# A change to a kernel

A Trainium2 kernel in raw Bass. Each change is traced through the code before it is run; then its result is given, and at the end why.

## The inputs

From the reference program:

~~~python
kernel_name = 'mk_adj_preln_d1_adj_r2_5f6166'
_drawn_inputs = setup_inputs
def setup_inputs(seed: int=0):
    np.random.seed(seed)
    _w = jnp.asarray
    def _rec_inputs():
        import jax
        import jax.numpy as jnp
        _gk = jax.random.key(seed)
        x = 7.22e-05 + 1 * jax.random.normal(jax.random.fold_in(_gk, 1), (64, 128, 1024), jnp.float32)
        _a = jax.random.bernoulli(jax.random.fold_in(_gk, 2), 0.03125, (128, 128))
        _a = jnp.logical_or(_a, jnp.swapaxes(_a, -1, -2))
        _a = jnp.logical_or(_a, jnp.eye(128, dtype=bool))
        _af = _a.astype(jnp.float32)
        _af = _af * jax.random.uniform(jax.random.fold_in(_gk, 3), (128, 128), jnp.float32, 0.05, 0.27663)
        adj = _af
        return (x, adj)
    x, adj = _rec_inputs()
    def _L0_gnn_setup():
        import jax, jax.numpy as jnp
        import numpy as np
        N, B, T = (1024, 16, 128)
        key = jax.random.key(seed)
        k1, k2, k3, k4 = jax.random.split(key, 4)
        x = jax.random.normal(k1, (B, T, N), dtype=jnp.float32)
        weight = jax.random.normal(k2, (T, T), dtype=jnp.float32) * (1.0 / np.sqrt(T))
        bias = jax.random.normal(k3, (T,), dtype=jnp.float32) * 0.01
        u = jax.random.uniform(k4, (N * N, 2), dtype=jnp.float32, minval=1e-06, maxval=1.0 - 1e-06)
        gumbel = -jnp.log(-jnp.log(u))
        return {'x': x, 'weight': weight, 'bias': bias, 'gumbel': gumbel}
    _L0_gnn_all = _L0_gnn_setup()
    _L0_gnn_in = {k: v for k, v in _L0_gnn_all.items() if k in ('bias', 'gumbel')}
    del _L0_gnn_all
    return {'x': x, 'adj': adj, 'L0_gnn_bias': _L0_gnn_in['bias'], 'L0_gnn_gumbel': _L0_gnn_in['gumbel']}
def setup_inputs(seed=0):
    import zlib
    import numpy as np
    out = dict(_drawn_inputs(seed))
    spreads = {}
    factors = {'L0_gnn_bias': 6.683, 'L0_gnn_gumbel': 5.902}
    for name, (base, spread) in spreads.items():
        noise = np.random.default_rng([zlib.crc32(name.encode()), seed]).standard_normal(out[name].shape)
        drawn = base * np.exp(spread * noise) if base else spread * noise
        out[name] = jnp.asarray(drawn.astype(out[name].dtype))
    for name, factor in factors.items():
        out[name] = (out[name] * factor).astype(out[name].dtype)
    return out
~~~

## The kernel

This version passes the check below. Parts that the changes do not touch are left out, as marked.

~~~python
from contextlib import ExitStack
import concourse.bass as bass
from concourse import mybir
ALU = mybir.AluOpType
ACT = mybir.ActivationFunctionType
AX_X = mybir.AxisListType.X
F32 = mybir.dt.float32
F16 = mybir.dt.float16
BF16 = mybir.dt.bfloat16
P = 128
BODY1 = 16
KEPT = (0, 8)
KEEP_AFTER = (4, 15)
POOL_SUMS = (0, 3, 6, 8, 12)
VECTOR_SUMS = (10, 12, 14)
NORM_GROUPS = ((0, 2), (2, 2), (4, 4), (8, 4), (12, 2), (14, 2))
BODY = 8
RESIDENT = 0
GUMBEL_SLOTS = 7
GUMBEL_AFTER = (1, 5, 9, 13)
EPS = 1e-5
NORM_MIN = 1e-12
TINY = 1e-30
COMMON_SCALE = 0.125
W_SCALE = 1024.0
Y_SCALE = 256.0
A_SCALE = 2.0 ** 14
Q_MIN = 1e-6
def gnn_kernel(nc, x, adj, bias, gumbel, out):
    B, T, N = x.shape
    C = N // P
    H = 512
    TRIPS1, TRIPS = B // BODY1, B // BODY
    NG, HS = len(NORM_GROUPS), 8
    PAIRS = BODY // 2
    HC = C // 2
    NP, NT, NK = len(POOL_SUMS), BODY1 - len(POOL_SUMS), len(KEPT)
    TENSOR_SUMS = tuple(j for j in range(BODY1) if j not in POOL_SUMS)
# ... lines 39 to 41 left out
    with ExitStack() as ctx:
        def sb(name, shape, dt=F32):
            return ctx.enter_context(nc.sbuf_tensor(name, shape, dt))
        def sem(name):
            return ctx.enter_context(nc.semaphore(name))
# ... lines 47 to 54 left out
        ident = sb("ident", [P, P])
# ... lines 56 to 69 left out
        minus_one = sb("minus_one", [P, 4])
        neg_half = sb("neg_half", [P, C])
        neg_quarter = sb("neg_quarter", [P, C])
        rstd = sb("rstd", [P, B])
        nbias = sb("nbias", [P, B])
        norm2 = sb("norm2", [P, C])
        rnorm = sb("rnorm", [P, C])
        degree = sb("degree", [P, C])
        degree_min = sb("degree_min", [P, C])
        has_deg = sb("has_deg", [P, C])
        q_raw = sb("q_raw", [P, C])
        qf = sb("qf", [P, C])
        row_count = sb("row_count", [P, C])
        alone = sb("alone", [P, C])
        col2 = sb("col2", [P, 2])
        top = sb("top", [1, 2])
        top_b = sb("top_b", [P, 2])
        k0 = sb("k0", [P, 2])
        w_count = sb("w_count", [P, 2])
        q_top = sb("q_top", [P, 1])
        q_inv = sb("q_inv", [P, 1])
        kappa = sb("kappa", [P, 1])
        w_out = sb("w_out", [P, 1])
        w_abs = obuf[:, 2, 0:P]
        adjm = xring[:, 0:4, :].bitcast(BF16).rearrange("p a (b n) -> p (a b) n", b=2)
        nmask = xring[:, 4:8, :].bitcast(BF16).rearrange("p a (b n) -> p (a b) n", b=2)
        S, sq, xn = (hring[:, k, :] for k in (0, 1, 3))
        x1 = ([xring[:, k, :] for k in range(8)] + [ybuf[:, k, :] for k in range(7)] + [obuf[:, 0, :]])
        gum7 = a16[:, :, :, :, :].bitcast(F32).rearrange("p k m c n -> p (k m c n)").rearrange(
            "p (r n) -> p r n", r=GUMBEL_SLOTS)
        gum = [gum7[:, k, :] for k in range(GUMBEL_SLOTS)] + [
            obuf[:, 2:4, :].rearrange("p a n -> p (a n)")]
        g0, g1 = ([g.rearrange("p (d g) -> p g d", g=2)[:, k, :] for g in gum] for k in (0, 1))
        margin = g0
        h1 = [hring[:, k, :] for k in range(4)] + [zbuf[:, k, :] for k in (1, 2, 3)] + [obuf[:, 1, :]]
        acc = zbuf[:, 0, :]
        def tile16(half, mat, k, dt=F16):
            return a16[:, half, mat, 2 * k:2 * k + 2, :].bitcast(dt).rearrange("p c n -> p (c n)")
        masked = [tile16(e // 4, 5 + e // 2 % 2, e % 2) for e in range(C)]
        adjt = [tile16(e // 4, 1 + e // 2 % 2, e % 2, BF16) for e in range(C)]
        masked_t = [tile16(0, 0, k) for k in (0, 1)]
        square_t = [a16[:, 0, m, :, :].bitcast(F32).rearrange("p c n -> p (c n)") for m in (3, 4)]
        rows_hi, rows_lo = xring[:, 4:8, :], xring[:, 0:4, :]
        spare = hring[:, 3:5, :].rearrange("p a (b n) -> p (a b) n", b=2)
        x_first = {j: obuf[:, j, :] for j in (1, 2, 3)}
        z = zbuf[:, :, :].rearrange("p a (b n) -> p (a b) n", b=2)
        y16 = ybuf[:, :, :].bitcast(F16).rearrange("p a n -> p (a n)").rearrange(
            "p (q k u n) -> p q k u n", q=2, k=2, u=7)
        h32 = hring[:, 2, :]
        h16 = [hring[:, k, :].bitcast(F16).rearrange("p (k n) -> p k n", k=2) for k in (0, 1)]
        o = [[obuf[:, 2 * q + b, :] for b in (0, 1)] for q in (0, 1)]
        ps = ctx.enter_context(nc.psum_tensor("ps", [P, 8, H], F32))
        pair = [ps[:, 2 * k:2 * k + 2, :].rearrange("p a n -> p (a n)") for k in range(4)]
        ps_avg = pair[0]
        ps_xw1 = pair[1]
        ps_w = ps[:, 7, :]
        ps_norm = ps[:, 6, 0:C]
        ps_bc = pair[1]
        ps_sim = [pair[2], pair[0]]
        ps_sym = [pair[1], pair[3], pair[2], pair[0]]
        ps_com = [pair[1], pair[0]]
        ps_adjt = pair[2]
        ps_top = [ps[:, 6, :], ps[:, 0, :]]
        ps_q = pair[2]
        ps_a, ps_b, ps_d = ([ps[:, 3 * q + k, :] for q in (0, 1)] for k in range(3))
        ps_xw2 = pair[3]
        s_consts = sem("consts_loaded")
        s_x1 = [sem(f"x1_loaded{j}") for j in range(BODY1)]
        s_gum = [sem(f"gumbel_loaded{k}") for k in range(C)]
        s_x2 = [sem(f"x2_loaded{j}") for j in range(BODY)]
        s_store = [sem(f"stored{k}") for k in range(4)]
        s_ident = sem("ident_built")
        s_wabs = sem("w_abs_ready")
        s_wsum = sem("w_sums_ready")
        s_w = sem("w_unit_ready")
        s_wchain = sem("w_chain")
        s_bn = sem("bn_stats_done")
        s_bnseen = sem("bn_stats_seen")
        s_mom = sem("moments_ready")
        s_pchain = sem("pool_chain")
        s_norm = sem("norms_ready")
        s_h = sem("h_ready")
        s_hpe = sem("h_summed_by_tensor")
        s_hpool = sem("h_summed_by_pool")
        s_xw1 = sem("xw1_ready")
# ... lines 155 to 168 left out
        s_com = sem("common_ready")
        s_alone = sem("alone_ready")
        s_edge = sem("lonely_loops_dropped")
        s_adjtp = sem("adj_transposed")
        s_adjt = sem("adj_transposed_in_sbuf")
        s_m = sem("masked_count_ready")
        s_mt = sem("masked_count_transposed_ready")
        s_deg = sem("degree_ready")
        s_degmin = sem("degree_bounded")
        s_qraw = sem("q_raw_ready")
        s_q = sem("q_ready")
        s_qrow = sem("q_row_in_psum")
        s_colmax = sem("column_maxima_ready")
        s_topT = sem("maxima_transposed")
        s_top = sem("top_ready")
        s_topb = sem("top_broadcast")
        s_cnt = sem("top_count_read")
        s_k0 = sem("k0_ready")
        s_kap = sem("kappa_chain")
        s_wout = sem("w_out_ready")
        s_e = sem("root_ready")
        s_a32 = sem("a32_ready")
        s_t = sem("t_ready")
        s_t3 = sem("t3_ready")
        s_ahi = sem("a_high_ready")
        s_alo = sem("a_low_ready")
        s_xf = [sem(f"x_first_loaded{j}") for j in (1, 2, 3)]
        s_h32 = sem("h32_ready")
        s_hhi = sem("h_high_ready")
        s_hlo = sem("h_low_ready")
        s_xw2 = sem("xw2_ready")
        s_z = sem("z_ready")
        s_zs = sem("z_sums_ready")
        s_yhi = sem("y_high_ready")
        s_y = sem("y_ready")
        s_mm = sem("product_ready")
        s_v = sem("partial_sum_read")
        s_c = sem("block_read")
        s_out = sem("out_ready")
        block = ctx.enter_context(nc.Block())
        def norm_group(j):
            return [a + n > j for a, n in NORM_GROUPS].index(True)
        CHUNKS = [c + HC * k for c in range(HC) for k in (0, 1)]
        LO, HI = slice(0, H), slice(H, N)
        GROUPS = ((0, 2), (2, 1), (3, 2), (5, 2))
        MADE = (0, 3, 2, 4, 5, 1, 6)
# ... lines 215 to 222 left out
            def load1(i, j):
                sp.wait_ge(s_h, BODY1 * (i - 1) + j + 1)
                sp.dma_start(x1[j], x[BODY1 * i + j]).then_inc(s_x1[j], 16)
            def load_gumbel(c):
                sp.dma_start(gum[c], gumbel_rows[c]).then_inc(s_gum[c], 16)
# ... lines 228 to 246 left out
            def store_and_reload(i, j, more):
                sp.wait_ge(s_out, BODY * i + j + 1)
                sp.dma_start(out[BODY * i + j], o[j // 2 % 2][j % 2]).then_inc(s_store[j % 4], 16)
                if more:
                    sp.dma_start(xring[:, j, :], x[BODY * (i + 1) + j]).then_inc(s_x2[j], 16)
# ... lines 252 to 259 left out
        def _(pool):
            nc.gpsimd.memset(neg_half[:], -0.5).then_inc(s_pchain, 1)
            nc.gpsimd.memset(eps[:], EPS).then_inc(s_pchain, 1)
            nc.gpsimd.memset(minus_one[:], -1.0).then_inc(s_pchain, 1)
            nc.gpsimd.memset(acc, 0.0).then_inc(s_pchain, 1)
            nc.gpsimd.memset(ones[:], 1.0).then_inc(s_pchain, 1)
            nc.gpsimd.memset(neg_quarter[:], -0.25).then_inc(s_pchain, 1)
            pool.wait_ge(s_pchain, 6)
            nc.gpsimd.affine_select(out=ident[:], in_=ones[:], compare_op=ALU.is_equal, fill=0.0, base=0,
                                    pattern=[[-1, P]], channel_multiplier=1).then_inc(s_ident, 1)
            pool.wait_ge(s_ident, 1)
            nc.gpsimd.tensor_copy(ident16[:], ident[:]).then_inc(s_ident, 1)
            def norms(i, g):
                i, g = i + g // NG, g % NG
                a, n = NORM_GROUPS[g]
                done = 6 + 3 * (NG * i + g)
                pool.wait_ge(s_mom, BODY1 * i + a + n)
                nc.gpsimd.tensor_tensor(var_eps[:, 0:n], moments[:, a:a + n, 1], eps[:, 0:n],
                                        ALU.add).then_inc(s_pchain, 1)
                nc.gpsimd.tensor_tensor(neg_mean[:, 0:n], moments[:, a:a + n, 0], minus_one[:, 0:n],
                                        ALU.mult).then_inc(s_pchain, 1)
                pool.wait_ge(s_pchain, done + 2)
                r = rstd[:, bass.ds(BODY1 * i + a, n)]
                nc.gpsimd.tensor_tensor(r, var_eps[:, 0:n], neg_half[:, 0:n], ALU.pow).then_inc(s_pchain, 1)
                pool.wait_ge(s_pchain, done + 3)
                nc.gpsimd.tensor_tensor(nbias[:, bass.ds(BODY1 * i + a, n)], neg_mean[:, 0:n], r,
                                        ALU.mult).then_inc(s_norm, 1)
                pool.wait_ge(s_norm, NG * (i + 1) + g + 1)
            def add(i, j):
                k = POOL_SUMS.index(j)
                pool.wait_ge(s_h, BODY1 * i + j + 1)
                pool.wait_ge(s_hpool, NP * (i + 1) + k)
                nc.gpsimd.tensor_tensor(acc, acc, h1[j % HS], ALU.add).then_inc(s_hpool, 1)
            pool.sem_inc(s_hpool, NP)
            pool.sem_inc(s_norm, NG)
            def sums(i, more, except_for=()):
                for g, (a, n) in enumerate(NORM_GROUPS):
                    if more or g + 1 < NG:
                        norms(i, g + 1)
                    for j in range(a, a + n):
                        if j in POOL_SUMS and j not in except_for:
                            add(i, j)
            norms(0, 0)
            with pool.Fori(0, TRIPS1 - 1) as i:
                sums(i, True)
            sums(TRIPS1 - 1, False, VECTOR_SUMS)
            pool.wait_ge(s_n2s, 1)
            nc.gpsimd.tensor_tensor(rnorm[:], norm2[:], neg_half[:], ALU.pow).then_inc(s_rn, 1)
            def z_sums(r):
                pool.wait_ge(s_z, 2 * r + 2)
                pool.wait_ge(s_y, 4 * r + 4)
                nc.gpsimd.tensor_tensor(z[:, 4, :], z[:, 0, :], z[:, 3, :], ALU.add).then_inc(s_zs, 1)
                pool.wait_ge(s_zs, 4 * r + 1)
                nc.gpsimd.tensor_tensor(z[:, 5, :], z[:, 4, :], z[:, 1, :], ALU.subtract).then_inc(s_zs, 1)
                nc.gpsimd.tensor_tensor(z[:, 6, :], z[:, 1, :], z[:, 0, :], ALU.subtract).then_inc(s_zs, 1)
                pool.wait_ge(s_zs, 4 * r + 2)
                nc.gpsimd.tensor_tensor(z[:, 7, :], z[:, 2, :], z[:, 5, :], ALU.subtract).then_inc(s_zs, 1)
            def roots(n, a, b):
                pool.wait_ge(s_degmin, 2 * n + 2)
                nc.gpsimd.tensor_tensor(q_raw[:, a:b], degree_min[:, a:b], neg_quarter[:, a:b],
                                        ALU.pow).then_inc(s_qraw, 1)
            pool.wait_ge(s_cnt, 1)
            nc.gpsimd.tensor_tensor(k0[:, 1:2], k0[:, 0:1], neg_half[:, 0:1], ALU.pow).then_inc(s_k0, 1)
            z_sums(0)
            roots(0, 0, 6)
            z_sums(1)
            roots(1, 6, C)
            pool.wait_ge(s_a32, C)
            pool.wait_ge(s_t, 1)
            nc.gpsimd.tensor_tensor(rows_hi[:, :, HI], rows_lo[:, :, HI], rows_hi[:, :, HI],
                                    ALU.subtract).then_inc(s_t3, 1)
            with pool.Fori(2, TRIPS * PAIRS) as r:
                z_sums(r)
        @block.scalar
        def _(act):
            def relu1(i, j):
                act.wait_ge(s_norm, NG * (i + 1) + norm_group(j) + 1)
                last = (j + BODY1 - HS) % BODY1
                trip = i + 1 if j >= HS else i
                if last in POOL_SUMS:
                    act.wait_ge(s_hpool, NP * trip + POOL_SUMS.index(last) + 1)
                else:
                    act.wait_ge(s_hpe, NT * trip + TENSOR_SUMS.index(last) + 1)
                t = BODY1 * i + j
                nc.scalar.activation(h1[j % HS], x1[j], ACT.Relu, bias=nbias[:, bass.ds(t, 1)],
                                     scale=rstd[:, bass.ds(t, 1)]).then_inc(s_h, 1)
            def keep(n):
                act.wait_ge(s_xw1, n + 1)
                nc.scalar.activation(xw_res[:, bass.ds(n, 1), :].rearrange("p a n -> p (a n)"),
                                     ps_xw1, ACT.Copy).then_inc(s_xw1used, 1)
            act.wait_ge(s_wchain, 5)
            nc.scalar.activation(w_unit[:], w_inv[:], ACT.Copy).then_inc(s_w, 1)
            act.sem_inc(s_xw1used, 1)
            with act.Fori(0, TRIPS1) as i:
                for j in range(BODY1):
                    relu1(i, j)
                    if j in KEEP_AFTER:
                        keep(NK * i + KEEP_AFTER.index(j))
            for half, m in enumerate((LO, HI)):
                act.wait_ge(s_S, half + 1)
                nc.scalar.activation(sq[:, m], S[:, m], ACT.Square, scale=1.0 / B).then_inc(s_sq, 1)
            for c in range(0, C, 2):
                act.wait_ge(s_sym, c + 1)
                nc.scalar.activation(nmask[:, c, :], ps_sym[c % 4], ACT.Sign,
                                     accum_out=row_count[:, c:c + 1]).then_inc(s_mask[0], 1)
            def relu2(i, q, b):
# ... lines 366 to 380 left out
                bias, scale = nbias[:, bass.ds(t, 1)], rstd[:, bass.ds(t, 1)]
                nc.scalar.activation(h32, src, ACT.Relu, bias=bias, scale=scale).then_inc(s_h32, 1)
                nc.scalar.activation(h16[b][:, 0, :], src, ACT.Relu, bias=bias, scale=scale).then_inc(s_hhi, 1)
            def z_of(i, q, b):
                i, q = i + q // PAIRS, q % PAIRS
                j, r = 2 * q + b, PAIRS * i + q
                if b == 0:
                    act.wait_ge(s_y, 4 * r + 4)
                if j == RESIDENT:
                    src = xw_res[:, bass.ds(i, 1), :].rearrange("p a (m n) -> p (a m) n", m=2)
                else:
                    act.wait_ge(s_xw2, (BODY - 1) * i + j + 2)
                    src = ps_xw2.rearrange("p (m n) -> p m n", m=2)
                dst = z[:, 1:3, :] if b == 0 else z[:, 0:4:3, :]
                nc.scalar.activation(dst, src, ACT.Copy, scale=Y_SCALE / W_SCALE).then_inc(s_z, 1)
            def y_high(i, q, g):
                i, q = i + q // PAIRS, q % PAIRS
                r = PAIRS * i + q
                if g == 0:
                    act.wait_ge(s_z, 2 * r + 1)
                    act.wait_ge(s_mm, 7 * (r + 1))
                elif g == 1:
                    act.wait_ge(s_z, 2 * r + 2)
                else:
                    act.wait_ge(s_zs, 4 * r + 2 * g - 2)
                a, n = GROUPS[g]
                nc.scalar.activation(y16[:, q % 2, 0, a:a + n, :], z[:, a + 1:a + 1 + n, :],
                                     ACT.Copy).then_inc(s_yhi, 1)
            def partial(i, q, k):
                r = PAIRS * i + q
                if k == 0:
                    act.wait_ge(s_store[2 * (q % 2)], 16 * ((PAIRS // 2) * i + q // 2 + 1))
                    act.wait_ge(s_store[2 * (q % 2) + 1], 16 * ((PAIRS // 2) * i + q // 2 + 1))
                if k == 1:
                    act.wait_ge(s_c, 4 * r + 6)
                act.wait_ge(s_mm, 14 + 7 * r + (1, 2, 3)[k])
                dst = (o[q % 2][0][:, 0:H], p5[:], o[q % 2][0][:, H:N])[k]
                src = (ps_b, ps_d, ps_b)[k][q % 2]
                nc.scalar.activation(dst, src, ACT.Identity, bias=bias_sb[:, 0:1],
                                     scale=w_out[:, 0:1]).then_inc(s_v, 1)
            def act_pair(i, q, ahead1, ahead2):
                partial(i, q, 0)
# ... lines 423 to 437 left out
            def turned(e):
                act.wait_ge(s_adjtp, e + 1)
                nc.scalar.activation(adjt[e], ps_adjt, ACT.Copy).then_inc(s_adjt, 1)
            def degree_of(e):
                act.wait_ge(s_mt, e + 1)
                if e >= 2:
                    act.wait_ge(s_deg, e - 1)
                nc.scalar.activation(square_t[e % 2], masked_t[e % 2], ACT.Square,
                                     accum_out=degree[:, e:e + 1]).then_inc(s_deg, 1)
            relu2(0, 0, 1)
            z_of(0, 0, 0)
# ... lines 449 to 456 left out
            degree_of(1)
            relu2(0, 1, 1)
            turned(3)
            degree_of(2)
            y_high(0, 0, 2)
            turned(4)
            degree_of(3)
            y_high(0, 0, 3)
            turned(5)
            degree_of(4)
            z_of(0, 1, 0)
            y_high(0, 1, 0)
            turned(6)
            degree_of(5)
            z_of(0, 1, 1)
            y_high(0, 1, 1)
            turned(7)
            degree_of(6)
            degree_of(7)
            y_high(0, 1, 2)
            y_high(0, 1, 3)
            def square(rows, k, c):
                if k == 0 and c == 0:
                    act.wait_ge(s_kap, 3)
                act.wait_ge(s_e, HC * k + c + 1)
                nc.scalar.activation(rows[:, c, :], rows[:, c, :], ACT.Square,
                                     scale=kappa[:, 0:1]).then_inc(s_a32, 1)
            def high(mat, src):
                nc.scalar.activation(a16[:, 0, mat, :, :], src, ACT.Copy).then_inc(s_ahi, 1)
            for c in range(HC):
                square(rows_hi, 0, c)
            act.wait_ge(s_a32, HC)
            high(0, rows_hi[:, :, LO])
            square(rows_lo, 1, 0)
            square(rows_lo, 1, 1)
            act.wait_ge(s_t, 1)
            high(3, spare)
            square(rows_lo, 1, 2)
            square(rows_lo, 1, 3)
            act.wait_ge(s_a32, C)
            high(2, rows_lo[:, :, HI])
            act.wait_ge(s_t, 2)
            high(4, rows_hi[:, :, LO])
            act.wait_ge(s_t3, 1)
            high(5, rows_hi[:, :, HI])
            high(1, rows_lo[:, :, LO])
            act.wait_ge(s_wout, 1)
            partial(0, 0, 0)
# ... lines 505 to 518 left out
        def _(pe):
# ... lines 520 to 527 left out
            for m in range(2):
                nc.tensor.matmul(ps_avg[:, m * H:m * H + P], zeros[:], ones[:], start=True, stop=True,
                                 skip_group_check=True)
            def stay_awake(dst, n, start=True):
                for _ in range(n):
                    nc.tensor.matmul(dst, zeros[:], ones[:], start=start, stop=True, skip_group_check=True)
            def bcast(dst, col, half):
                for c in range(half * HC, (half + 1) * HC):
                    mm = nc.tensor.matmul(dst[:, c * P:(c + 1) * P], col[:, c:c + 1].broadcast_to([P, P]), ident[:],
                                          start=True, stop=True, skip_group_check=True)
                return mm
            pe.wait_ge(s_w, 1)
            def sums(i, except_for=()):
                for j in range(BODY1):
                    h = h1[j % HS]
                    if j in KEPT:
                        pe.wait_ge(s_h, BODY1 * i + j + 1)
                        pe.wait_ge(s_xw1used, NK * i + KEPT.index(j) + 1)
                        for c in range(C):
                            mm = nc.tensor.matmul(ps_xw1[:, c * P:(c + 1) * P], h[:, c * P:(c + 1) * P], w_unit[:],
                                                  start=True, stop=True, skip_group_check=True)
                        mm.then_inc(s_xw1, 1)
                    if j in TENSOR_SUMS and j not in except_for:
                        pe.wait_ge(s_h, BODY1 * i + j + 1)
                        for m in (LO, HI):
                            mm = nc.tensor.matmul(ps_avg[:, m], ident[:], h[:, m], start=False, stop=True,
                                                  skip_group_check=True)
                        mm.then_inc(s_hpe, 1)
            with pe.Fori(0, TRIPS1 - 1) as i:
                sums(i)
            sums(TRIPS1 - 1, VECTOR_SUMS)
            stay_awake(ps[:, 6, 2 * P:3 * P], 12)
            for c in range(C):
                pe.wait_ge(s_sq, c // HC + 1)
                mm = nc.tensor.matmul(ps_norm[:, c:c + 1], sq[:, c * P:(c + 1) * P], ones[:, 0:1],
                                      start=True, stop=True, skip_group_check=True)
            mm.then_inc(s_n2, 1)
            stay_awake(ps[:, 7, 2 * P:3 * P], 7)
            pe.wait_ge(s_rn, 1)
            for half in (0, 1):
                bcast(ps_bc, rnorm, half).then_inc(s_bc, 1)
            for c in range(C):
                if c >= 2:
                    pe.wait_ge(s_adj, c - 1)
                for m in range(2):
                    if c == 0:
                        pe.wait_ge(s_xn, m + 1)
                    mm = nc.tensor.matmul(ps_sim[c % 2][:, m * H:(m + 1) * H], xn[:, c * P:(c + 1) * P],
                                          xn[:, m * H:(m + 1) * H], start=True, stop=True)
                mm.then_inc(s_sim, 1)
            def sym_start(c):
                for m in (LO, HI):
                    nc.tensor.matmul(ps_sym[c % 4][:, m], ident16[:], adjm[:, c, m], start=True, stop=False,
                                     skip_group_check=True)
                nc.tensor.matmul(ps_sym[c % 4][:, c * P:(c + 1) * P], ident16[:], ident16[:],
                                 start=False, stop=False, skip_group_check=True)
            def sym_part(c, k):
                return nc.tensor.matmul(ps_sym[c % 4][:, k * P:(k + 1) * P], adjm[:, k, c * P:(c + 1) * P], ident16[:],
                                        start=False, stop=True, skip_group_check=True)
            for k in range(C):
# ... lines 588 to 593 left out
                if k >= 1:
                    for c in (0, 1):
                        mm = sym_part(c, k)
                        if k == C - 1:
                            mm.then_inc(s_sym, 1)
            for c in range(2, C):
                if c >= 4:
                    pe.wait_ge(s_mask[c % 2], c // 2 - 1)
                sym_start(c)
                for k in range(C):
                    mm = sym_part(c, k)
                mm.then_inc(s_sym, 1)
            def turn(n):
                pe.wait_ge(s_colmax, n + 1)
                nc.tensor.transpose(ps_top[n][0:1, 0:P], col2[:, n:n + 1], ident[:]).then_inc(s_topT, 1)
            def spread(n):
                pe.wait_ge(s_top, n + 1)
                nc.tensor.matmul(ps_top[n][:, P:P + 1], ones[0:1, :], top[:, n:n + 1], start=True, stop=True,
                                 skip_group_check=True).then_inc(s_topb, 1)
            def turn_adj(e):
                if e == 0:
                    pe.wait_ge(s_edge, C)
                pe.wait_ge(s_adjt, e)
                c = CHUNKS[e]
                for k in range(C):
                    mm = nc.tensor.matmul(ps_adjt[:, k * P:(k + 1) * P], adjm[:, k, c * P:(c + 1) * P], ident16[:],
                                          start=True, stop=True, skip_group_check=True)
                mm.then_inc(s_adjtp, 1)
            def xw_of(i, q, b):
                i, q = i + q // PAIRS, q % PAIRS
# ... lines 624 to 631 left out
                for c in range(C):
                    for hk, wk in ((0, 0), (0, 1), (1, 0)):
                        mm = nc.tensor.matmul(ps_xw2[:, c * P:(c + 1) * P], h16[b][:, hk, c * P:(c + 1) * P],
                                              w16[:, wk, :], start=(hk == wk == 0), stop=(hk == 1),
                                              skip_group_check=True)
                mm.then_inc(s_xw2, 1)
            pe.wait_ge(s_mask[0], 3)
            pe.wait_ge(s_mask[1], 3)
            for e, c in enumerate(CHUNKS):
# ... lines 641 to 643 left out
                for k in range(C):
                    if e == 0:
                        for n in {c % 2, k % 2}:
                            pe.wait_ge(s_mask[n], max(c, k) // 2 + 1)
                    if e >= 1 and k == HC:
                        turn_adj(e)
                    for m in range(2):
                        mm = nc.tensor.matmul(ps_com[e % 2][:, m * H:(m + 1) * H], nmask[:, k, c * P:(c + 1) * P],
                                              nmask[:, k, m * H:(m + 1) * H], start=(k == 0), stop=(k == C - 1),
                                              skip_group_check=True)
                mm.then_inc(s_com, 1)
                if e == 0:
                    turn(0)
                    turn_adj(0)
                if e == 1:
                    spread(0)
                    xw_of(0, 0, 1)
                if e == 3:
                    xw_of(0, 1, 0)
                if e == 6:
                    xw_of(0, 1, 1)
            pe.wait_ge(s_m, C)
            turn(1)
            pe.wait_ge(s_adjt, C)
            for half in (0, 1):
                for c in range(half * HC, (half + 1) * HC):
                    e = CHUNKS.index(c)
                    mm = nc.tensor.matmul(ps_q[:, c * P:(c + 1) * P], qf[:, e:e + 1].broadcast_to([P, P]), ident[:],
                                          start=True, stop=True, skip_group_check=True)
                mm.then_inc(s_qrow, 1)
            spread(1)
            def product(q, u, mat, bank, start):
                for c in range(HC):
                    for yk, ak in ((0, 0), (0, 1), (1, 0)):
                        mm = nc.tensor.matmul(bank[q % 2], y16[:, q % 2, yk, u, c * P:(c + 1) * P],
                                              a16[:, ak, mat, c, :], start=(start and c == yk == ak == 0),
                                              stop=(c == HC - 1 and yk == 1), skip_group_check=True)
                mm.then_inc(s_mm, 1)
            def pe_pair(i, q, ahead1, first=False):
                r = PAIRS * i + q
                def made(mat):
                    if first:
                        pe.wait_ge(s_alo, MADE.index(mat) + 1)
                pe.wait_ge(s_y, 4 * r + 5)
                pe.wait_ge(s_c, 4 * r + 4)
                made(0)
                product(q, 0, 0, ps_b, True)
                if ahead1:
                    xw_of(i, q + 1, 0)
                pe.wait_ge(s_y, 4 * r + 7)
                made(3)
                product(q, 3, 3, ps_d, True)
                pe.wait_ge(s_v, 3 * r + 1)
                made(4)
                product(q, 4, 4, ps_b, False)
                if ahead1:
                    xw_of(i, q + 1, 1)
                pe.wait_ge(s_y, 4 * r + 8)
                pe.wait_ge(s_v, 3 * r + 2)
                product(q, 6, 2, ps_d, False)
                pe.wait_ge(s_v, 3 * r + 3)
                made(5)
                product(q, 5, 5, ps_b, False)
                made(1)
                product(q, 1, 1, ps_a, True)
                pe.wait_ge(s_c, 4 * r + 10)
                made(6)
                product(q, 2, 6, ps_b, False)
            pe_pair(0, 0, False, True)
            pe.wait_ge(s_e, C)
            for q in range(1, PAIRS):
                pe_pair(0, q, True)
            with pe.Fori(1, TRIPS - 1) as i:
                for q in range(PAIRS):
                    pe_pair(i, q, True)
            for q in range(PAIRS):
                pe_pair(TRIPS - 1, q, q + 1 < PAIRS)
        @block.vector
        def _(dve):
            dve.sem_inc(s_c, 8)
            dve.sem_inc(s_y, 4)
            dve.sem_inc(s_hlo, 1)
            nc.vector.memset(zeros[:], 0.0).then_inc(s_wchain, 1)
            dve.wait_ge(s_consts, 32)
            nc.vector.scalar_tensor_tensor(out=w_abs, in0=w[:], scalar=-1.0, in1=w[:], op0=ALU.mult,
                                           op1=ALU.max).then_inc(s_wabs, 1)
            dve.wait_ge(s_wsum, 1)
            nc.vector.tensor_scalar(w_inv[:], ps_w[:, 0:P], TINY, None, ALU.max).then_inc(s_wchain, 1)
            nc.vector.tensor_scalar(w_sum[:], ps_w[:, P:P + 1], TINY, None, ALU.max).then_inc(s_wchain, 1)
            dve.wait_ge(s_wchain, 3)
            nc.vector.reciprocal(w_unit[:], w_inv[:]).then_inc(s_wchain, 1)
            dve.wait_ge(s_wchain, 4)
            nc.vector.scalar_tensor_tensor(out=w_inv[:], in0=w_unit[:], scalar=W_SCALE, in1=w[:], op0=ALU.mult,
                                           op1=ALU.mult).then_inc(s_wchain, 1)
            dve.wait_ge(s_wchain, 5)
            nc.vector.tensor_copy(w16[:, 0, :], w_inv[:]).then_inc(s_wchain, 1)
# ... lines 740 to 753 left out
            def margin_of(c):
                dve.wait_ge(s_gum[c], 16)
                nc.vector.tensor_tensor(margin[c], g1[c], g0[c], ALU.subtract).then_inc(s_margin, 1)
# ... lines 757 to 776 left out
            dve.wait_ge(s_n2, 1)
            nc.vector.tensor_scalar(norm2[:], ps_norm, NORM_MIN ** 2, None, ALU.max).then_inc(s_n2s, 1)
            margin_of(4)
            for half, m in enumerate((LO, HI)):
                dve.wait_ge(s_bc, half + 1)
                dve.wait_ge(s_S, half + 1)
                nc.vector.scalar_tensor_tensor(out=xn[:, m], in0=S[:, m], scalar=1.0 / B, in1=ps_bc[:, m],
                                               op0=ALU.mult, op1=ALU.mult).then_inc(s_xn, 1)
            for c in range(C):
                if c >= 1 and c + 4 < C:
# ... lines 787 to 794 left out
            for k in (0, 1):
                dve.wait_ge(s_mask[k], C // 2)
            nc.vector.tensor_scalar(alone[:], row_count[:], 1.5, None, ALU.is_lt).then_inc(s_alone, 1)
            nc.vector.tensor_reduce(col2[:, 0:1], row_count[:], AX_X, ALU.max).then_inc(s_colmax, 1)
            dve.wait_ge(s_alone, 1)
            def top_of(n):
                dve.wait_ge(s_topT, n + 1)
                nc.vector.tensor_reduce(top[:, n:n + 1], ps_top[n][0:1, 0:P], AX_X, ALU.max).then_inc(s_top, 1)
            def h_low(i, q, b):
                i, q = i + q // PAIRS, q % PAIRS
                j = 2 * q + b
                if j == RESIDENT:
                    return
                n = (BODY - 1) * i + j - 1
                dve.wait_ge(s_h32, n + 1)
                dve.wait_ge(s_hhi, n + 1)
                nc.vector.tensor_tensor(h16[b][:, 1, :], h32, h16[b][:, 0, :], ALU.subtract).then_inc(s_hlo, 1)
            for c in range(C):
                d = adjm[:, c, c * P:(c + 1) * P]
                nc.vector.scalar_tensor_tensor(out=d, in0=ident16[:], scalar=alone[:, c:c + 1], in1=d,
                                               op0=ALU.mult, op1=ALU.is_lt).then_inc(s_edge, 1)
            def y_low(i, q, g):
                i, q = i + q // PAIRS, q % PAIRS
                dve.wait_ge(s_yhi, 4 * (PAIRS * i + q) + g + 1)
                a, n = GROUPS[g]
                nc.vector.tensor_tensor(y16[:, q % 2, 1, a:a + n, :], z[:, a + 1:a + 1 + n, :],
                                        y16[:, q % 2, 0, a:a + n, :], ALU.subtract).then_inc(s_y, 1)
            def mask(e):
                dve.wait_ge(s_com, e + 1)
                nc.vector.scalar_tensor_tensor(out=masked[e], in0=ps_com[e % 2], scalar=COMMON_SCALE,
                                               in1=adjm[:, CHUNKS[e], :], op0=ALU.mult, op1=ALU.mult).then_inc(s_m, 1)
            def mask_t(e):
                dve.wait_ge(s_com, e + 1)
                dve.wait_ge(s_adjt, e + 1)
                if e >= 2:
                    dve.wait_ge(s_deg, e - 1)
                nc.vector.scalar_tensor_tensor(out=masked_t[e % 2], in0=ps_com[e % 2], scalar=COMMON_SCALE,
                                               in1=adjt[e], op0=ALU.mult, op1=ALU.mult).then_inc(s_mt, 1)
            def bound(n, a, b):
                dve.wait_ge(s_deg, b)
                nc.vector.tensor_scalar(degree_min[:, a:b], degree[:, a:b], TINY, None, ALU.max).then_inc(s_degmin, 1)
                nc.vector.tensor_scalar(has_deg[:, a:b], degree[:, a:b], 0.0, None, ALU.is_gt).then_inc(s_degmin, 1)
            def root(n, a, b):
                dve.wait_ge(s_degmin, 2 * n + 2)
                dve.wait_ge(s_qraw, n + 1)
                nc.vector.tensor_tensor(qf[:, a:b], q_raw[:, a:b], has_deg[:, a:b], ALU.mult).then_inc(s_q, 1)
            dve.wait_ge(s_edge, C)
            top_of(0)
            mask(0)
            h_low(0, 0, 1)
            dve.wait_ge(s_topb, 1)
            nc.vector.tensor_scalar(k0[:, 0:1], ps_top[0][:, P:P + 1], COMMON_SCALE, None, ALU.mult).then_inc(s_cnt, 1)
            mask_t(0)
            dve.wait_ge(s_cnt, 1)
            nc.vector.tensor_scalar(w_count[:, 0:1], w_sum[:, 0:1], k0[:, 0:1], 1.0 / (A_SCALE * Y_SCALE), ALU.mult,
                                    ALU.mult).then_inc(s_cnt, 1)
            mask(1)
            y_low(0, 0, 0)
# ... lines 853 to 867 left out
            mask_t(6)
            y_low(0, 1, 0)
            bound(0, 0, 6)
            mask_t(7)
            mask(7)
            root(0, 0, 6)
            y_low(0, 1, 1)
            bound(1, 6, C)
            root(1, 6, C)
            dve.wait_ge(s_q, 2)
            nc.vector.tensor_reduce(col2[:, 1:2], qf[:], AX_X, ALU.max).then_inc(s_colmax, 1)
            def rooted(rows, k, c):
                e = 2 * c + k
                nc.vector.scalar_tensor_tensor(out=rows[:, c, :], in0=masked[e], scalar=qf[:, e:e + 1], in1=ps_q,
                                               op0=ALU.mult, op1=ALU.mult).then_inc(s_e, 1)
            def low(mat, src):
                dve.wait_ge(s_ahi, MADE.index(mat) + 1)
                nc.vector.tensor_tensor(a16[:, 1, mat, :, :], src, a16[:, 0, mat, :, :],
                                        ALU.subtract).then_inc(s_alo, 1)
            top_of(1)
            y_low(0, 1, 2)
            dve.wait_ge(s_qrow, 2)
            rooted(rows_hi, 0, 0)
            dve.wait_ge(s_topb, 2)
            nc.vector.tensor_scalar(q_top[:], ps_top[1][:, P:P + 1], Q_MIN, None, ALU.max).then_inc(s_kap, 1)
            rooted(rows_hi, 0, 1)
            dve.wait_ge(s_kap, 1)
            nc.vector.reciprocal(q_inv[:], q_top[:]).then_inc(s_kap, 1)
            rooted(rows_hi, 0, 2)
            dve.wait_ge(s_kap, 2)
            dve.wait_ge(s_k0, 1)
            nc.vector.tensor_scalar(kappa[:], q_inv[:], k0[:, 1:2], A_SCALE ** 0.5, ALU.mult,
                                    ALU.mult).then_inc(s_kap, 1)
            dve.wait_ge(s_cnt, 2)
            nc.vector.tensor_scalar(w_out[:], q_top[:], q_top[:, 0:1], w_count[:, 0:1], ALU.mult,
                                    ALU.mult).then_inc(s_wout, 1)
            rooted(rows_hi, 0, 3)
            rooted(rows_lo, 1, 0)
            rooted(rows_lo, 1, 1)
            dve.wait_ge(s_a32, HC)
            nc.vector.tensor_tensor(spare, rows_hi[:, :, HI], rows_hi[:, :, LO], ALU.subtract).then_inc(s_t, 1)
            rooted(rows_lo, 1, 2)
            rooted(rows_lo, 1, 3)
            low(0, rows_hi[:, :, LO])
            low(3, spare)
            dve.wait_ge(s_a32, C)
            dve.wait_ge(s_t, 1)
            dve.wait_ge(s_alo, 1)
            nc.vector.tensor_tensor(rows_hi[:, :, LO], rows_lo[:, :, HI], spare, ALU.subtract).then_inc(s_t, 1)
            low(2, rows_lo[:, :, HI])
            low(4, rows_hi[:, :, LO])
            dve.wait_ge(s_t, 2)
            dve.wait_ge(s_alo, 2)
            nc.vector.tensor_tensor(spare, rows_lo[:, :, LO], rows_hi[:, :, LO], ALU.subtract).then_inc(s_t, 1)
            low(5, rows_hi[:, :, HI])
            low(1, rows_lo[:, :, LO])
            def upper0(i, q):
                r, ob = PAIRS * i + q, o[q % 2][0]
                dve.wait_ge(s_mm, 14 + 7 * r + 4)
                dve.wait_ge(s_v, 3 * r + 3)
                nc.vector.scalar_tensor_tensor(out=ob[:, HI], in0=ps_d[q % 2], scalar=w_out[:, 0:1], in1=ob[:, HI],
                                               op0=ALU.mult, op1=ALU.add).then_inc(s_c, 1)
            def upper1(i, q):
                r, ob = PAIRS * i + q, o[q % 2][1]
                dve.wait_ge(s_mm, 14 + 7 * r + 5)
                dve.wait_ge(s_v, 3 * r + 2)
                nc.vector.scalar_tensor_tensor(out=ob[:, HI], in0=ps_b[q % 2], scalar=w_out[:, 0:1], in1=p5[:],
                                               op0=ALU.mult, op1=ALU.add).then_inc(s_c, 1)
            def add_x(i, q, b):
                j, ob = 2 * q + b, o[q % 2][b]
                dve.wait_ge(s_c, 8 + 4 * (PAIRS * i + q) + 3 + b)
                dve.wait_ge(s_x2[j], 16 * (i + 1))
                nc.vector.tensor_tensor(ob, ob, xring[:, j, :], ALU.add).then_inc(s_out, 1)
            def lower0(i, q):
                r, ob = PAIRS * i + q, o[q % 2][0]
                dve.wait_ge(s_mm, 14 + 7 * r + 6)
                nc.vector.scalar_tensor_tensor(out=ob[:, LO], in0=ps_a[q % 2], scalar=w_out[:, 0:1], in1=ob[:, LO],
                                               op0=ALU.mult, op1=ALU.add).then_inc(s_c, 1)
            def lower1(i, q):
                r, ob = PAIRS * i + q, o[q % 2][1]
                dve.wait_ge(s_mm, 14 + 7 * r + 7)
                nc.vector.tensor_scalar(ob[:, LO], ps_b[q % 2], w_out[:, 0:1], bias_sb[:, 0:1], ALU.mult,
                                        ALU.add).then_inc(s_c, 1)
# ... lines 951 to 986 left out
_INS = ["x", "adj", "L0_gnn_bias", "L0_gnn_gumbel"]
_OUTS = [((64, 128, 1024), "float32")]
def kernel(**inputs):
# ... lines 990 to 995 left out
    for name in _INS:
        a = _np.ascontiguousarray(inputs[name])
        arrays[f"in_{name}_dram"] = a
        args.append(nc.dram_tensor(f"in_{name}_dram", a.shape, _mybir.dt.from_np(a.dtype), kind="ExternalInput").ap())
    for i, (shape, dtype) in enumerate(_OUTS):
        dt = _mybir.dt.from_np(_np.dtype(dtype))
        args.append(nc.dram_tensor(f"out_{i}_dram", shape, dt, kind="ExternalOutput").ap())
# ... lines 1003 to 1007 left out
~~~

## The check

Each version is built for the chip and then run in the instruction-level simulator with its race detector on. The run must end, and the outputs must be finite and agree with the reference within bounds. A version can fail by a data race, a semaphore race, a deadlock, NaN or inf, wrong values, a read of memory that it has not written, or a refusal by the build. The simulator fills memory that was never written with NaN and refuses most reads of bytes that still belong to an earlier tile.

## Change 1, to the kernel above

~~~diff
--- before.py
+++ after.py
@@ -88,8 +88,9 @@
         w_count = sb("w_count", [P, 2])
         q_top = sb("q_top", [P, 1])
         q_inv = sb("q_inv", [P, 1])
-        kappa = sb("kappa", [P, 1])
+        kappa = sb("kappa", [P, C])
         w_out = sb("w_out", [P, 1])
+        kappa_lo = kappa[:, HC:C]
         w_abs = obuf[:, 2, 0:P]
         adjm = xring[:, 0:4, :].bitcast(BF16).rearrange("p a (b n) -> p (a b) n", b=2)
         nmask = xring[:, 4:8, :].bitcast(BF16).rearrange("p a (b n) -> p (a b) n", b=2)
@@ -109,6 +110,7 @@
         adjt = [tile16(e // 4, 1 + e // 2 % 2, e % 2, BF16) for e in range(C)]
         masked_t = [tile16(0, 0, k) for k in (0, 1)]
         square_t = [a16[:, 0, m, :, :].bitcast(F32).rearrange("p c n -> p (c n)") for m in (3, 4)]
+        q_row = square_t[1]
         rows_hi, rows_lo = xring[:, 4:8, :], xring[:, 0:4, :]
         spare = hring[:, 3:5, :].rearrange("p a (b n) -> p (a b) n", b=2)
         x_first = {j: obuf[:, j, :] for j in (1, 2, 3)}
@@ -130,7 +132,7 @@
         ps_com = [pair[1], pair[0]]
         ps_adjt = pair[2]
         ps_top = [ps[:, 6, :], ps[:, 0, :]]
-        ps_q = pair[2]
+        ps_q, ps_q2 = pair[2], pair[1]
         ps_a, ps_b, ps_d = ([ps[:, 3 * q + k, :] for q in (0, 1)] for k in range(3))
         ps_xw2 = pair[3]
         s_consts = sem("consts_loaded")
@@ -187,6 +189,8 @@
         s_kap = sem("kappa_chain")
         s_wout = sem("w_out_ready")
         s_e = sem("root_ready")
+        s_elo = sem("lower_root_ready")
+        s_qsb = sem("q_row_in_sbuf")
         s_a32 = sem("a32_ready")
         s_t = sem("t_ready")
         s_t3 = sem("t3_ready")
@@ -324,6 +328,9 @@
             roots(0, 0, 6)
             z_sums(1)
             roots(1, 6, C)
+            pool.wait_ge(s_qsb, 1)
+            for c in range(HC):
+                nc.gpsimd.tensor_tensor(rows_lo[:, c, :], masked[2 * c + 1], q_row, ALU.mult).then_inc(s_elo, 1)
             pool.wait_ge(s_a32, C)
             pool.wait_ge(s_t, 1)
             nc.gpsimd.tensor_tensor(rows_hi[:, :, HI], rows_lo[:, :, HI], rows_hi[:, :, HI],
@@ -475,12 +482,15 @@
             degree_of(7)
             y_high(0, 1, 2)
             y_high(0, 1, 3)
+            act.wait_ge(s_qrow, 2)
+            act.wait_ge(s_deg, C)
+            nc.scalar.activation(q_row, ps_q2, ACT.Copy).then_inc(s_qsb, 1)
             def square(rows, k, c):
                 if k == 0 and c == 0:
-                    act.wait_ge(s_kap, 3)
-                act.wait_ge(s_e, HC * k + c + 1)
+                    act.wait_ge(s_kap, 4)
+                act.wait_ge((s_e, s_elo)[k], c + 1)
                 nc.scalar.activation(rows[:, c, :], rows[:, c, :], ACT.Square,
-                                     scale=kappa[:, 0:1]).then_inc(s_a32, 1)
+                                     scale=(kappa_lo[:, c:c + 1] if k else kappa[:, 0:1])).then_inc(s_a32, 1)
             def high(mat, src):
                 nc.scalar.activation(a16[:, 0, mat, :, :], src, ACT.Copy).then_inc(s_ahi, 1)
             for c in range(HC):
@@ -665,13 +675,14 @@
             pe.wait_ge(s_m, C)
             turn(1)
             pe.wait_ge(s_adjt, C)
-            for half in (0, 1):
-                for c in range(half * HC, (half + 1) * HC):
+            for dst in (ps_q, ps_q2):
+                for c in range(C):
                     e = CHUNKS.index(c)
-                    mm = nc.tensor.matmul(ps_q[:, c * P:(c + 1) * P], qf[:, e:e + 1].broadcast_to([P, P]), ident[:],
+                    mm = nc.tensor.matmul(dst[:, c * P:(c + 1) * P], qf[:, e:e + 1].broadcast_to([P, P]), ident[:],
                                           start=True, stop=True, skip_group_check=True)
                 mm.then_inc(s_qrow, 1)
-            spread(1)
+                if dst is ps_q:
+                    spread(1)
             def product(q, u, mat, bank, start):
                 for c in range(HC):
                     for yk, ak in ((0, 0), (0, 1), (1, 0)):
@@ -710,7 +721,8 @@
                 made(6)
                 product(q, 2, 6, ps_b, False)
             pe_pair(0, 0, False, True)
-            pe.wait_ge(s_e, C)
+            pe.wait_ge(s_e, HC)
+            pe.wait_ge(s_qsb, 1)
             for q in range(1, PAIRS):
                 pe_pair(0, q, True)
             with pe.Fori(1, TRIPS - 1) as i:
@@ -886,7 +898,7 @@
                                         ALU.subtract).then_inc(s_alo, 1)
             top_of(1)
             y_low(0, 1, 2)
-            dve.wait_ge(s_qrow, 2)
+            dve.wait_ge(s_qrow, 1)
             rooted(rows_hi, 0, 0)
             dve.wait_ge(s_topb, 2)
             nc.vector.tensor_scalar(q_top[:], ps_top[1][:, P:P + 1], Q_MIN, None, ALU.max).then_inc(s_kap, 1)
@@ -896,18 +908,17 @@
             rooted(rows_hi, 0, 2)
             dve.wait_ge(s_kap, 2)
             dve.wait_ge(s_k0, 1)
-            nc.vector.tensor_scalar(kappa[:], q_inv[:], k0[:, 1:2], A_SCALE ** 0.5, ALU.mult,
+            nc.vector.tensor_scalar(kappa[:, 0:1], q_inv[:], k0[:, 1:2], A_SCALE ** 0.5, ALU.mult,
                                     ALU.mult).then_inc(s_kap, 1)
             dve.wait_ge(s_cnt, 2)
             nc.vector.tensor_scalar(w_out[:], q_top[:], q_top[:, 0:1], w_count[:, 0:1], ALU.mult,
                                     ALU.mult).then_inc(s_wout, 1)
             rooted(rows_hi, 0, 3)
-            rooted(rows_lo, 1, 0)
-            rooted(rows_lo, 1, 1)
+            dve.wait_ge(s_kap, 3)
+            nc.vector.tensor_scalar(kappa_lo, qf[:].rearrange("p (c k) -> p k c", k=2)[:, 1, :], kappa[:, 0:1], None,
+                                    ALU.mult).then_inc(s_kap, 1)
             dve.wait_ge(s_a32, HC)
             nc.vector.tensor_tensor(spare, rows_hi[:, :, HI], rows_hi[:, :, LO], ALU.subtract).then_inc(s_t, 1)
-            rooted(rows_lo, 1, 2)
-            rooted(rows_lo, 1, 3)
             low(0, rows_hi[:, :, LO])
             low(3, spare)
             dve.wait_ge(s_a32, C)
~~~

### Trace

1. Hunks, in order.
- `kappa` grows from [P,1] to [P,C]; `kappa_lo` is its columns 4:8 (28 bytes more per partition).
- `q_row` names `square_t[1]`, the F32 view of `a16[:,0,4]`.
- `ps_q2` names `pair[1]`, PSUM banks 2 and 3; `ps_q` stays on banks 4 and 5.
- New semaphores: `s_elo`, `s_qsb`.
- Pool: four products into `rows_lo` (xring 0:4), after `s_qsb`.
- ACT: copies `ps_q2` to `q_row`; `square` waits `s_kap` 4 and `s_e` or `s_elo`, with a per-chunk scale for the low rows.
- PE: the broadcast is made twice, one `s_qrow` per copy, with `spread(1)` between. The guard before q=1 becomes `s_e` HC plus `s_qsb` 1.
- DVE: waits `s_qrow` 1, makes `kappa_lo`, and loses four `rooted(rows_lo…)`.

2. Values. CHUNKS is [0,4,1,5,2,6,3,7], so e=2c+k, and the low rows use e=1,3,5,7. The old result was (kappa·masked[e]·qf[:,e]·q)². The new one squares masked[2c+1]·q_row with scale `kappa_lo[:, c:c+1]`. The view `qf[:].rearrange("p (c k) -> p k c", k=2)[:,1,:]` picks columns 1,3,5,7, shape [P,4], the same as `kappa_lo`. So c=0 gets qf[1], c=2 gets qf[5] and c=3 gets qf[7]. The algebra is equal. TINY bounds the degree, so q_raw stays finite (1e-30 to the power -0.25 is about 3e7), and `has_deg` zeroes lonely rows.

3. Operands. `a16[:,0,4]` is [P,4,512] F16, or 1024 F32 after the bitcast, matching the [P,1024] of `ps_q2`, `rows_lo[:, c, :]` and `masked`. Pool touches SBUF only: `rows_lo`, `masked`, `q_row`. One input is F16 and the other F32; the Trainium skill does not give a rule against this for an ordinary multiply, and describes the elementwise path as computing in fp32. The PSUM read is on ACT, which may read PSUM; a pair-wide ACT read already appears as `ps_xw1`. ACT takes a [128,1] pointer as scale. DVE gets an F32 pointer scalar `kappa[:,0:1]`.

4. Are the old readers of banks 2 and 3 done when PE writes `ps_q2`? Even e puts `ps_com[0]` in `pair[1]`, read by `mask` and `mask_t`. PE has waited `s_m` C, covering all masks. For `mask_t(6)`: `turn(1)` waits `s_colmax` 2, DVE reduces after `s_q` 2, which needs `bound(1, 6, C)` on `s_deg` 8, and `degree_of(7)` waited `s_mt` 8. So every `mask_t` completed. For banks 4 and 5, `pe.wait_ge(s_adjt, C)` closes ACT's reads of `ps_adjt`.

5. Who reuses banks 2 and 3 while ACT reads `ps_q2`? ps_d[0] is bank 2, written by `product(q, 3, 3, ps_d, True)` in pair 0, ahead of the new `s_qsb` wait. Could it collide? It needs `made(3)`, `s_alo` 2; `low(3)` needs `s_ahi` 2; `high(3, spare)` follows `square(rows_lo, 1, 0)`, and `s_elo` 1 is made by Pool after `s_qsb` 1. To be sure that the chain does not rest on ACT's issue order alone: `high(3)` is issued only after ACT met the wait on `s_elo` 1, which itself implies the copy completed. Bank 2 is safe. Pair 0 also uses banks 0 and 1, outside `ps_q2`. Pair 1 uses banks 3, 4, 5: bank 3 is released by `s_qsb` 1, and 4 and 5 by `s_e` HC, since only four `rooted` calls now read `ps_q`.

6. PE writes banks 2 and 3 while DVE starts `rooted(rows_hi, 0, 0)` on banks 4 and 5, after `s_qrow` 1. These are different banks. `spread(1)` writes bank 0, after `s_top` 2, so DVE's `top_of(1)` read is over; the `q_top` read waits `s_topb` 2. No pair shares a bank.

7. `q_row` bytes. Earlier writer: `degree_of` with odd e, on ACT; `act.wait_ge(s_deg, C)` orders it. Next writer of the half-0 bytes: `high(4, …)`. Pool must have finished reading `q_row`: ACT reached `square(rows_lo, 1, 3)` only at `s_elo` 4, before `high(4)`. The masked tiles lie in mats 5 and 6 of both halves. `high(5)` follows those squares, and `low(5)` follows `dve.wait_ge(s_a32, C)`, which needs all four low squares. `low(0)` and `low(3)`, issued earlier, write half 1 of mats 0 and 3, not masked bytes. The transfers of mat 6 are in lines left out; MADE puts it last.

8. `rows_lo` is the same memory as `adjm`. Pool now overwrites it: are `mask` on DVE and `turn_adj` on PE done? Pool waits `s_qsb` 1, ACT waited `s_qrow` 2, and PE passed `s_m` 8 and `s_adjt` 8 before those matmuls. That covers the mask reads and, through `s_adjtp`, all turns. The same chain hands `masked`, written by DVE, to Pool.

9. Semaphore counts. `s_kap`: q_top 1, reciprocal 2, kappa 3, kappa_lo 4, all on DVE; ACT waits 4, and DVE waits 3 before reading `kappa`. `s_elo` reaches 4 and the waits are 1..4. `s_e` reaches 4, and the high squares wait 1..4. `s_a32` is still eight from ACT alone. `s_qrow` is two from PE in order, waited at 1 and 2. No wait can be met by a different engine's increment.

10. Does anything cycle? ACT's copy needs `s_qrow` 2; PE needs `s_colmax` 2 and `s_top` 2 from DVE. DVE's path there needs `root(1)`, hence Pool's `roots(1, 6, C)`, placed before Pool's new wait. ACT has already issued `y_high(0, 1, 3)`, whose `s_zs` 8 comes from `z_sums(1)`, before `roots(1)`. DVE issues `kappa_lo` before waiting `s_a32` HC, so ACT's `s_kap` 4 is met. Pool then makes `s_elo`, ACT squares, and DVE's `s_a32` C is reached. A printed wait on `s_e` above 4 would hang, but the two such waits (ACT `square`, PE) were both changed.

11. Downstream. Pool's `rows_hi` HI subtraction reads `rows_lo` after `s_a32` C, so its own four products and ACT's squares are finished. The DVE update of `rows_hi[:, :, LO]` and both `spare` writes keep their `s_alo` waits. The first xring reload sits in lines left out (SP); the printed diff does not alter it.

12. Weighing. No fault was found. The riskiest new access is the ACT read of `ps_q2` in bank 2 against pair 0's `ps_d` product; it is closed by `made(3)` reaching back through `s_elo` to `s_qsb`. The remaining doubt is mixed-dtype input on Pool and the unseen lines of SP, `xw_of` and `relu2`. The forecast is that the version should pass.

Verdict before the run: it passes the check (chance of passing: 92 in 100).

### Result

The version passed the check. It also gave the right result on a Trainium2 chip.

## Why change 1 passed

A near version failed with a data race:

~~~text
PsumBankConflict: PSUM bank conflict (core 0): Activation READ(ps) and the earlier DVE READ(ps) both use PSUM bank 4, partitions 0-31, and nothing orders them: the earlier instruction is DVE instruction #276 and engine Activation is only synchronized with DVE instructions through #273.
[cut]
~~~

From that version to this one:

~~~diff
--- before.py
+++ after.py
@@ -133,5 +133,5 @@
         ps_adjt = pair[2]
         ps_top = [ps[:, 6, :], ps[:, 0, :]]
-        ps_q = pair[2]
+        ps_q, ps_q2 = pair[2], pair[1]
         ps_a, ps_b, ps_d = ([ps[:, 3 * q + k, :] for q in (0, 1)] for k in range(3))
         ps_xw2 = pair[3]
@@ -485,5 +485,5 @@
             act.wait_ge(s_qrow, 2)
             act.wait_ge(s_deg, C)
-            nc.scalar.activation(q_row, ps_q, ACT.Copy).then_inc(s_qsb, 1)
+            nc.scalar.activation(q_row, ps_q2, ACT.Copy).then_inc(s_qsb, 1)
             def square(rows, k, c):
                 if k == 0 and c == 0:
@@ -676,11 +676,12 @@
             turn(1)
             pe.wait_ge(s_adjt, C)
-            for half in (0, 1):
-                for c in range(half * HC, (half + 1) * HC):
+            for dst in (ps_q, ps_q2):
+                for c in range(C):
                     e = CHUNKS.index(c)
-                    mm = nc.tensor.matmul(ps_q[:, c * P:(c + 1) * P], qf[:, e:e + 1].broadcast_to([P, P]), ident[:],
+                    mm = nc.tensor.matmul(dst[:, c * P:(c + 1) * P], qf[:, e:e + 1].broadcast_to([P, P]), ident[:],
                                           start=True, stop=True, skip_group_check=True)
                 mm.then_inc(s_qrow, 1)
-            spread(1)
+                if dst is ps_q:
+                    spread(1)
             def product(q, u, mat, bank, start):
                 for c in range(HC):
@@ -898,5 +899,5 @@
             top_of(1)
             y_low(0, 1, 2)
-            dve.wait_ge(s_qrow, 2)
+            dve.wait_ge(s_qrow, 1)
             rooted(rows_hi, 0, 0)
             dve.wait_ge(s_topb, 2)
~~~

The version holds because the q row now exists twice in PSUM. PE writes it to `ps_q` (`pair[2]`, banks 4 and 5) for DVE's `rooted(rows_hi, …)`, and to `ps_q2` (`pair[1]`, banks 2 and 3) for ACT's copy into `q_row`. The deciding line is `nc.scalar.activation(q_row, ps_q2, ACT.Copy)`.

In the near version that line read `ps_q`. ACT waited only for `s_qrow` 2 and `s_deg`, while DVE, after the same `s_qrow` 2, read `ps_q` in `rooted`. Neither engine waited for the other. The message says so: an Activation read and an earlier DVE read both use bank 4, with nothing ordering them. DVE instruction #276 is likely a `rooted(rows_hi, …)` call; the message does not name the line.

The rule comes from the PSUM skill page as well as the message: two engines may not access one bank and quadrant at once, reads against reads included.

The second copy needs its own protection. Bank 2 is also `ps_d` of pair 0, whose first product waits `made(3)`; that reaches back through `high(3, spare)`, `square(rows_lo, 1, 0)`, `s_elo` 1 and Pool's wait on `s_qsb` 1. Bank 3 waits for `pe.wait_ge(s_qsb, 1)` before pair 1.

The trace in hindsight. The forecast was right. Steps 5 and 6 decided it: they place ACT's and DVE's reads in different banks and trace bank 2 to `s_qsb` 1 through `made(3)`. Step 4 closes the older readers of banks 2 to 5.

One step is false in part. Step 11 says that "both `spare` writes keep their `s_alo` waits". Only the second does, with `dve.wait_ge(s_alo, 2)`; the first waits `s_a32` HC alone, and needs no more, since it comes before `high(3, spare)` and `low(3, spare)` read it. Step 10 holds for the printed lines: the old ACT wait ran to 8 through `HC * k + c + 1`, the old PE wait was for C, and both were changed.

Step 7 left mat 6's transfers to left-out lines, and step 11 the xring reload; the pass settles both for the simulator. The mixed-dtype doubt of step 3 is settled by the build, and the chip result was right.

To carry over. When a change gives a PSUM result a second reader on another engine, check that the two reads are ordered or lie in different banks, since two reads also collide; then check who next writes the bank of any added copy.
